# A change to a kernel

A Trainium2 kernel in raw Bass. Each change is traced through the code before it is run; then its result is given, and at the end why.

## The inputs

The reference program's inputs, by name, type and shape:

~~~text
x: float32 [8, 256, 128]
ctx_1024: float32 [8, 64, 128]
L0_attn_W_Q: float32 [16, 64, 128]
L0_attn_W_K: float32 [16, 64, 128]
L0_attn_W_V: float32 [16, 64, 128]
L0_attn_W_O: float32 [16, 128, 64]
L0_xattn_Wq: float32 [128, 128]
L0_xattn_bq: float32 [128]
L0_xattn_Wk: float32 [128, 128]
L0_xattn_bk: float32 [128]
L0_xattn_Wv: float32 [128, 128]
L0_xattn_bv: float32 [128]
L0_xattn_Wo: float32 [128, 128]
L0_xattn_bo: float32 [128]
L0_ffn_router_w: float32 [128, 14]
L0_ffn_rms_w: float32 [14, 128]
L0_ffn_w1: float32 [14, 128, 256]
L0_ffn_w2: float32 [14, 256, 128]
L0_ffn_rms_w_s: float32 [2, 128]
L0_ffn_w1_s: float32 [2, 128, 256]
L0_ffn_w2_s: float32 [2, 256, 128]
L1_attn_W_q: float32 [512, 128]
L1_attn_W_k: float32 [512, 128]
L1_attn_W_v: float32 [128, 128]
L1_attn_W_alpha_w: float32 [512, 128]
L1_attn_W_alpha_b: float32 [512]
L1_attn_W_o: float32 [128, 128]
L1_xattn_Wq: float32 [128, 128]
L1_ffn_router_w: float32 [64, 128]
L1_ffn_e_bias: float32 [64]
L1_ffn_Wg: float32 [64, 128, 64]
L1_ffn_Wu: float32 [64, 128, 64]
L1_ffn_Wd: float32 [64, 64, 128]
L1_ffn_SWg: float32 [128, 128]
L1_ffn_SWu: float32 [128, 128]
L1_ffn_SWd: float32 [128, 128]
~~~

## The kernel

This version passes the check below. Parts that the changes do not touch are left out, as marked.

~~~python
import math
from contextlib import ExitStack
import numpy as np
import concourse.bass as bass
from concourse import mybir
from concourse.alu_op_type import AluOpType as ALU
ACT = mybir.ActivationFunctionType
AX = mybir.AxisListType
F32 = mybir.dt.float32
F32R = mybir.dt.float32r
ds = bass.ds
B, S, D = 8, 256, 128
N = B * S
T = N // 128
SC = 64
CH = 512
NC_ = N // CH
H0, DH = 16, 64
PAIRS = H0 // 2
HX, DX = 16, 8
E0, E0R, HID = 16, 14, 256
H1 = 8
E1, I1, K1 = 64, 64, 8
LN_EPS, RMS_EPS, EPS = 1e-5, 1.1920929e-07, 1e-8
BIG = 1e30
def decoder_program(nc, a, out):
    CTX_PE = {"ck_ready": 1, "cv_ready": 2, "kn_ready": 3, "gt_ready": 4, "g2_ready": 5, "ke_ready": 6, "ve_ready": 7, "kk_ready": 8}
    CTX_ACT = {"ck_exp": 1, "cv_done": 2, "wq_hi": 3, "g2_done": 11, "ke_done": 12, "ve_done": 13, "kk_done": 14}
    CTX_DVE = {"ck_neg": 1, "ck_done": 2, "kn_sum": 3, "gbt_done": 4, "wq_lo": 5, "wr_split": 7}
    CTX_POOL = {"ck_sq": 1, "kn_done": 2}
    ctx = ExitStack()
    sems = {}
    def sem(name):
        if name not in sems:
            sems[name] = ctx.enter_context(nc.semaphore(name))
        return sems[name]
    def sb(name, shape, dt=F32, scope=ctx):
        return scope.enter_context(nc.sbuf_tensor(name, shape, dt))
    with ctx:
        PS = ctx.enter_context(nc.psum_tensor("PS", [128, 8 * CH], F32))
        def bank(n, w=CH, k=1):
            return PS[:, n * CH:n * CH + (k - 1) * CH + w]
        Xp = sb("Xp", [128, (B + 1) * S])
        X = Xp[:, S:].rearrange("p (t d) -> p t d", d=D)
# ... lines 45 to 60 left out
        ctxT = sb("ctxT", [128, B * SC])
# ... lines 62 to 78 left out
        wqe = sb("wqe", [128, 2, 128])
        KK = sb("KK", [128, B * SC])
        vE = sb("vE", [64, B, 128])
# ... lines 82 to 99 left out
        VO = sb("VO", [128, 2, H0, 128], F32, sa)
        P = sb("P", [128, 4, 768], F32, sa)
        PT = sb("PT", [128, 2, 2, 384], F32, sa)
# ... lines 103 to 114 left out
        GBT = sb("GBT", [128, B, 128], F32, cx)
# ... lines 116 to 120 left out
        EQ = sb("EQ", [128, N], F32, sbs)
        RQ = sb("RQ", [128, N], F32, sbs)
        Q = sb("Q", [128, N], F32, sbs)
        SQ = sb("SQ", [128, N], F32, sbs)
        sbs.close()
        sc = ExitStack()
        XS = sb("XS", [128, T, 128], F32, sc)
        LT = sb("LT", [16, N], F32, sc)
# ... lines 129 to 133 left out
        RPL = sb("RPL", [128, T, 8], F32, sc)
        RP = sb("RP", [128, T, 20], F32, sc)
        GI = sb("GI", [128, T, 128], F32R, sc)
        SELT = sb("SELT", [128, N], F32R, sc)
# ... lines 138 to 142 left out
        SG = sb("SG", [128, 2, CH], F32, sc)
        Hf = sb("Hf", [128, 4, CH], F32, sc)
        HH = sb("HH", [128, 4, CH], F32R, sc)
        HL = sb("HL", [128, 4, CH], F32R, sc)
        OT = sb("OT", [128, N], F32, sc)
        sc.close()
        sd = ExitStack()
        VP = sb("VP", [128, N], F32, sd)
        AB64 = sb("AB64", [64, 2, S], F32, sd)
        mb = sb("mb", [64, S + 1], F32, sd)
        db = sb("db", [64, S + 1], F32, sd)
        ea = sb("ea", [64, S], F32, sd)
        eb = sb("eb", [64, S], F32, sd)
        rd = sb("rd", [64, S], F32, sd)
        wu = sb("wu", [64, 2, S], F32, sd)
        WUr = sb("WUr", [128, 2, S], F32R, sd)
        dsel = [sb(f"dsel{k}", [128, H1, 128], F32R, sd) for k in range(2)]
        sd1 = ExitStack()
        QS = sb("QS", [128, 2, CH], F32, sd1)
        PR = sb("PR", [128, 2, CH], F32, sd1)
        ZA = sb("ZA", [128, T, CH], F32, sd1)
        ZR = sb("ZR", [128, T, CH], F32, sd1)
        ABs = sb("ABs", [128, 2, T, H1], F32, sd1)
        ABt = sb("ABt", [128, 2, 2, H1, B], F32, sd1)
        VS = sb("VS", [128, N], F32, sd1)
        sd1.close()
        kTe = sb("kTe", [128, B * SC], F32, sd)
        R = H1 * S
        Wb = [sb(f"Wb{k}", [128, R], F32, sd) for k in range(2)]
        qb = sb("qb", [128, R], F32, sd)
        r0b = [sb(f"r0b{k}", [128, R], F32, sd) for k in range(2)]
        OD = qb
        dfb = [sb(f"dfb{k}", [128, R], F32, sd) for k in range(2)]
        sgb = sb("sgb", [128, R], F32, sd)
        gb = [sb(f"gb{k}", [128, R], F32, sd) for k in range(2)]
        rb = [sb(f"rb{k}", [128, R], F32, sd) for k in range(2)]
        sd.close()
        se = ExitStack()
        XTf = sb("XTf", [128, N], F32, se)
        SE = sb("SE", [128, T, SC], F32, se)
        PE_T = sb("PE_T", [64, N], F32, se)
# ... lines 184 to 187 left out
        FL = sb("FL", [64, N], F32, sf)
        SCo = sb("SCo", [128, T, E1], F32, sf)
        SF = sb("SF", [128, T, E1], F32, sf)
# ... lines 191 to 198 left out
        GS = sb("GS", [128, T, 12], F32, sf)
        F8 = sb("F8", [128, T, 8], F32, sf)
        FR = sb("FR", [128, T, 8], F32, sf)
        GR = sb("GR", [128, T, 12], F32, sf)
        gm = sb("gm", [128, T, 8], F32, sf)
        FM = sb("FM", [128, T, E1], F32, sf)
        FRP = sb("FRP", [128, T, E1], F32, sf)
# ... lines 206 to 213 left out
        FG = sb("FG", [128, 2, CH], F32, sf)
        FU = sb("FU", [128, 2, CH], F32, sf)
        FH = sb("FH", [128, 4, CH], F32, sf)
        FHH = sb("FHH", [128, 4, CH], F32R, sf)
        FHL = sb("FHL", [128, 4, CH], F32R, sf)
        OT1 = sb("OT1", [128, N], F32, sf)
        sf.close()
        NEG = -3e38
        F_STEPS, F_RECIP, F_GROUPS = 40, 2, 23
        SP_GROUPS = ((0, 6), (6, 12), (12, 16))
        block = ctx.enter_context(nc.Block())
        def piece(q):
            r, h = q // 2, q % 2
            return (h * 128, 128) if r == 0 else (256 + h * 256, 256)
        def scores(par, q):
            r, h = q // 2, q % 2
            c = (2 * par + r) * CH + h * (128 if r == 0 else 256)
            return PS[:, c:c + (128 if r == 0 else 256)]
        PTP = bank(4, CH, 2).rearrange("p (a c) -> p a c", a=2)[:, :, 0:384]
        UB, OB = bank(6), bank(7)
        def fold_bank(n):
            return bank(4 + n % 4)
        def cols(start, n):
            return slice(start, start + n) if isinstance(start, int) else ds(start, n)
        def sum_bank(t):
            return bank(4 + t // 4)[:, t % 4 * 128:t % 4 * 128 + 128]
        GATES_EXP, GATES_PLACED = 1, (10, 11, 12, 13)
        GATE_STEPS = 17
        STEPS = 2 * PAIRS
        def tiles(c):
            return range(4 * c, 4 * c + 4)
        def ln_stats(dve, n, c, src=None):
            for t in tiles(c):
                dve.bn_stats(st[:, t, :], src(t) if src else X[:, t, :]).then_inc(sem("ln_st"), 1)
            for t in tiles(c):
                dve.wait_ge(sem("ln_st"), T * n + t + 1)
                last = dve.bn_aggr(mv[:, t, :], st[:, t, :])
            last.then_inc(sem("ln_mv"), 1)
        def ln_factors(pool, n, c):
            cc, k = slice(4 * c, 4 * c + 4), NC_ * n + c + 1
            pool.wait_ge(sem("ln_mv"), k)
            pool.tensor_scalar(ms[:, cc], mv[:, cc, 1], LN_EPS, None, ALU.add).then_inc(sem("ln_ms"), 1)
            pool.tensor_scalar(nm[:, cc], mv[:, cc, 0], -1.0, None, ALU.mult).then_inc(sem("ln_ms"), 1)
            pool.wait_ge(sem("ln_ms"), 2 * k)
            pool.tensor_tensor(rs[:, cc], ms[:, cc], neghalf[:, cc], ALU.pow).then_inc(sem("ln_rs"), 1)
            pool.wait_ge(sem("ln_rs"), k)
            pool.tensor_tensor(nb[:, cc], nm[:, cc], rs[:, cc], ALU.mult).then_inc(sem("ln_nb"), 1)
        def ln_norm(act, n, c, src=None):
            act.wait_ge(sem("ln_nb"), NC_ * n + c + 1)
            for t in tiles(c):
                act.activation(X[:, t, :], src(t) if src else X[:, t, :], ACT.Identity, scale=rs[:, t:t + 1],
                               bias=nb[:, t:t + 1]).then_inc(sem("ln_x"), 1)
        def ln_transpose(pe, n, c, src=None, ready=None):
            for t in tiles(c):
                pe.wait_ge(sem(ready or "ln_x"), t + 1 if ready else T * n + t + 1)
                last = pe.transpose(bank(c)[:, t % 4 * 128:t % 4 * 128 + 128], (src or X)[:, t, :], ident[:, :])
            last.then_inc(sem("ln_T"), 1)
        def ln_hi(act, n, c):
            act.wait_ge(sem("ln_T"), NC_ * n + c + 1)
            act.activation(XTh[:, c * CH:c * CH + CH], bank(c), ACT.Copy).then_inc(sem("ln_hi"), 1)
        def ln_lo(dve, n, c):
            dve.wait_ge(sem("ln_hi"), NC_ * n + c + 1)
            dve.tensor_tensor(XTl[:, c * CH:c * CH + CH], bank(c), XTh[:, c * CH:c * CH + CH].bitcast(F32),
                              ALU.subtract).then_inc(sem("ln_lo"), 1)
        def in_turn(first, second, behind):
            for c in range(NC_ + behind):
                if c < NC_:
                    first(c)
                if c >= behind:
                    second(c - behind)
        @block.sync
        def _(sp):
            sp.dma_start(ctxT[:, :], a["ctxT"]).then_inc(sem("ctx_in"), 16)
# ... lines 287 to 296 left out
                sp.dma_start(dst[tuple([slice(None)] * len(dst.shape))], a[name]).then_inc(sem("l1_in"), 16)
# ... lines 298 to 339 left out
            def divide(g, k):
                slot, par = (k - 1) % 4, (k - 1) % 2
                pool.wait_ge(sem("rl_done"), g + 1)
                for r, w in ((0, 128), (1, 256)):
                    v = P[:, slot, 256 * r:256 * r + 2 * w].rearrange("p (h c) -> p h c", h=2)
                    f = rl[:, par, 2 * r:2 * r + 2].rearrange("p (h o) -> p h o", o=1).to_broadcast([128, 2, w])
                    last = pool.tensor_tensor(v, v, f, ALU.mult)
                last.then_inc(sem("norm_done"), 1)
# ... lines 348 to 398 left out
            pool.wait_ge(sem("vp_done"), 2 * NC_)
# ... lines 400 to 404 left out
            def floor_terms(g, par):
                pool.wait_ge(sem("sgn_done"), g + 1)
                pool.wait_ge(sem("abs_done"), g + 1)
                pool.tensor_tensor(dfb[par][:, :], dfb[par][:, :], sgb[:, :], ALU.mult).then_inc(sem("signed_done"), 1)
                pool.wait_ge(sem("signed_done"), g + 2)
                pool.wait_ge(sem("scan2_done"), g + 1)
                later = lambda x: x[:, :].rearrange("p (h t) -> p h t", h=H1)[:, :, 1:]
                pool.tensor_tensor(later(gb[par]), later(dfb[par]), later(r0b[par]), ALU.add).then_inc(sem("floor_done"), 1)
# ... lines 413 to 443 left out
            def shared_rest(c):
                pool.wait_ge(sem("sh_hh"), c + 1)
                if c >= 2:
                    pool.wait_ge(sem("sh_down"), c - 1)
                pool.tensor_tensor(FHL[:, c % 2, :], FH[:, c % 2, :], FHH[:, c % 2, :].bitcast(F32), ALU.subtract).then_inc(sem("sh_hl"), 1)
# ... lines 449 to 476 left out
        def _(act):
            act.wait_ge(sem("ctx_pe"), CTX_PE["ck_ready"])
            act.activation(ce[:, :, :], bank(0).rearrange("p (a d) -> p a d", a=4), ACT.Exp).then_inc(sem("ctx_act"), 1)
            act.wait_ge(sem("ctx_pe"), CTX_PE["cv_ready"])
            act.activation(cv[:, :, :], bank(1).rearrange("p (a d) -> p a d", a=4), ACT.Copy).then_inc(sem("ctx_act"), 1)
            act.activation(wqh[:, :], wx[:, 3, :], ACT.Copy).then_inc(sem("ctx_act"), 1)
# ... lines 483 to 486 left out
            def split_x(b, slot):
                act.activation(xh[slot][:, :], xall[:, ds(b * S, S)] if not isinstance(b, int) else xall[:, b * S:b * S + S],
                               ACT.Copy).then_inc(sem("xh_done"), 1)
# ... lines 490 to 493 left out
            act.wait_ge(sem("ctx_pe"), CTX_PE["g2_ready"])
            for b in range(B):
                src = bank(2 + b % 2)[:, b // 2 * 128:b // 2 * 128 + 128]
                act.activation(G2[:, b, :], src, ACT.Copy, scale=kn[:, b:b + 1]).then_inc(sem("ctx_act"), 1)
            def exps(g, k):
                par, slot = (k - 1) % 2, (k - 1) % 4
                for q in range(4):
                    c, w = piece(q)
                    act.wait_ge(sem("masked"), g * 4 + q + 1)
                    last = act.activation(P[:, slot, c:c + w], P[:, slot, c:c + w], ACT.Exp, scale=-1.0,
                                          bias=mn[:, par, q:q + 1], accum_out=ls[:, par, q:q + 1])
                last.then_inc(sem("exp_done"), 1)
            with act.Fori(0, B // 2) as i:
                for k in range(STEPS):
                    g = i * STEPS + k
                    act.wait_ge(sem("u_ready"), g + 1)
                    act.activation(Uh[:, :], UB, ACT.Copy).then_inc(sem("u_hi"), 1)
                    exps(g, k)
                    act.wait_ge(sem("vo_ready"), g + 1)
                    t, q4 = k % 2, k % 8 // 2
                    act.activation(VO[:, t, 4 * q4:4 * q4 + 4, :], UB, ACT.Copy).then_inc(sem("vo_done"), 1)
                    if k in (4, 12):
                        split_x(i * 2 + (1 if k == 4 else 2), 1 if k == 4 else 0)
# ... lines 517 to 521 left out
            for c in range(NC_):
                act.wait_ge(sem("q_norm"), c + 1)
                act.activation(RQ[:, c * CH:c * CH + CH], bank(c), ACT.Ln, scale=float(DX)).then_inc(sem("q_ln"), 1)
            for c in range(NC_):
                act.wait_ge(sem("q_ln"), c + 1)
                act.activation(RQ[:, c * CH:c * CH + CH], RQ[:, c * CH:c * CH + CH], ACT.Exp, scale=-0.5).then_inc(sem("q_inv"), 1)
            def norm_and_scale(c):
                ln_norm(act, 1, c)
                act.wait_ge(sem("rms"), 4 * c + 4)
                for t in tiles(c):
                    act.wait_ge(sem("ln_x"), T + t + 1)
                    act.activation(XS[:, t, :], X[:, t, :], ACT.Copy, scale=rs2[:, t:t + 1]).then_inc(sem("xs_done"), 1)
            in_turn(norm_and_scale, lambda c: ln_hi(act, 1, c), 1)
            for c in range(NC_):
                act.wait_ge(sem("router_T"), c + 1)
                act.activation(LT[:, c * CH:c * CH + CH], bank(4 + c)[0:16, :], ACT.Copy).then_inc(sem("router_out"), 1)
            def gates_out(c):
                act.wait_ge(sem("gates_T"), c + 1)
                act.activation(SELT[:, c * CH:c * CH + CH], bank(4 + c % 2), ACT.Copy).then_inc(sem("gates_out"), 1)
            def round_h(U, k):
                act.wait_ge(sem("h_done"), U + 2)
                act.activation(HH[:, (k - 1) % 4, :], Hf[:, (k - 1) % 4, :], ACT.Copy).then_inc(sem("hh_done"), 1)
            def silu_unit(U, k):
                act.wait_ge(sem("h_done"), U + 1)
                act.wait_ge(sem("up_ready"), U + 1)
                act.activation(SG[:, k % 2, :], bank(6 + k % 2), ACT.Silu).then_inc(sem("sg_done"), 1)
# ... lines 548 to 561 left out
            for c in range(NC_):
                act.wait_ge(sem("down_done"), E0 * 8 + 3 + 16)
                act.activation(OT[:, c * CH:c * CH + CH], bank(c), ACT.Copy).then_inc(sem("sums_out"), 1)
            in_turn(lambda c: ln_norm(act, 2, c, sum_bank), lambda c: ln_hi(act, 2, c), 1)
            for first, end in SP_GROUPS:
                for t in range(first, end):
                    act.wait_ge(sem("dq_ready"), t + 1)
                    if t >= 2:
                        act.wait_ge(sem("pr_done"), t - 1)
                    act.activation(QS[:, t % 2, :], bank(4 + t % 2), ACT.Copy).then_inc(sem("qs_done"), 1)
                    act.wait_ge(sem("dz_ready"), t + 1)
                    act.activation(ZA[:, t, :], bank(6 + t % 2), ACT.Abs).then_inc(sem("z_abs"), 1)
                    act.wait_ge(sem("z_abs"), t + 1)
                    act.activation(ZA[:, t, :], ZA[:, t, :], ACT.Exp, scale=-1.0).then_inc(sem("z_exp"), 1)
                for t in range(first, end):
                    act.wait_ge(sem("z_exp"), t + 1)
                    act.activation(ZA[:, t, :], ZA[:, t, :], ACT.Ln, bias=1.0).then_inc(sem("z_ln"), 1)
            act.wait_ge(sem("ctx_pe"), CTX_PE["ke_ready"])
            act.activation(kTe[:, :], bank(4), ACT.Copy).then_inc(sem("ctx_act"), 1)
            act.wait_ge(sem("ctx_pe"), CTX_PE["ve_ready"])
            act.activation(vE[:, :, :], bank(5, CH, 2)[0:64, :].rearrange("p (b d) -> p b d", b=B), ACT.Copy).then_inc(sem("ctx_act"), 1)
            act.wait_ge(sem("ctx_pe"), CTX_PE["kk_ready"])
            act.activation(KK[:, :], bank(7), ACT.Copy, scale=1.0 / math.sqrt(D)).then_inc(sem("ctx_act"), 1)
            act.wait_ge(sem("ea_arg"), 1)
            act.activation(ea[:, :], ea[:, :], ACT.Exp).then_inc(sem("e_ab"), 1)
            act.activation(eb[:, :], eb[:, :], ACT.Exp).then_inc(sem("e_ab"), 1)
            def head_selector(b, slot):
                src = (sel2[:, ds(b, 64)] if not isinstance(b, int) else sel2[:, b:b + 64]).bitcast(F32)
                act.activation(dsel[slot][:, :, :], src.rearrange("p (h k) -> p h k", k=B)[:, :, 0:1].to_broadcast([128, H1, 128]),
                               ACT.Copy).then_inc(sem("dsel_done"), 1)
            head_selector(0, 0)
            act.wait_ge(sem("w_copied"), 2)
            with act.Fori(0, B // 2) as i:
                for k in range(2):
                    g = i * 2 + k
                    act.wait_ge(sem("scan2_done"), g + 1)
                    for r in range(4):
                        act.wait_ge(sem("w_bc"), g * 4 + r + 1)
                        act.activation(Wb[k][:, r * CH:r * CH + CH], bank(4 + r % 2), ACT.Copy).then_inc(sem("w_copied"), 1)
                    act.wait_ge(sem("u_bc"), g * 4 + 1)
                    head_selector(g + 1, 1 - k)
# ... lines 603 to 607 left out
            def sum_out(c):
                act.wait_ge(sem("y1_done"), 2 * c + 5)
                act.activation(OD[:, c * CH:c * CH + CH], bank(c), ACT.Copy).then_inc(sem("sums_out"), 1)
            act.wait_ge(sem("diff_done"), B + 1)
            for c in range(3):
# ... lines 613 to 616 left out
            def transposed(c):
                act.wait_ge(sem("ln_T"), 3 * NC_ + c + 1)
                act.activation(XTf[:, c * CH:c * CH + CH], bank(c), ACT.Copy).then_inc(sem("ln_hi"), 1)
            transposed(0)
            ln_norm(act, 3, 3, sum_bank)
# ... lines 622 to 626 left out
            for c in range(NC_):
                act.wait_ge(sem("e_T"), c + 1)
                act.activation(PE_T[:, c * CH:c * CH + CH], bank(c)[0:64, :], ACT.Copy).then_inc(sem("e_pt"), 1)
            in_turn(lambda c: ln_norm(act, 4, c), lambda c: ln_hi(act, 4, c), 1)
            for c in range(NC_):
                act.wait_ge(sem("router_T"), NC_ + c + 1)
                act.activation(FL[:, c * CH:c * CH + CH], bank(4 + c)[0:64, :], ACT.Copy).then_inc(sem("router_out"), 1)
                if c % 2:
                    h = c // 2
                    act.wait_ge(sem("logits_T"), h + 2)
                    act.activation(SCo[:, 8 * h:8 * h + 8, :], bank(4 + h).rearrange("p (t e) -> p t e", e=E1), ACT.Exp,
                                   scale=-1.0).then_inc(sem("f_exp"), 1)
            for c in range(NC_):
                act.wait_ge(sem("sh_g"), c + 1)
# ... lines 641 to 644 left out
                if c >= 2:
                    act.wait_ge(sem("sh_down"), c - 1)
                act.activation(FHH[:, c % 2, :], FH[:, c % 2, :], ACT.Copy).then_inc(sem("sh_hh"), 1)
            for h in range(2):
                act.wait_ge(sem("f_step"), F_STEPS - 1 + h)
                act.activation(GI1[:, 8 * h:8 * h + 8, 0:64], FM[:, 8 * h:8 * h + 8, :], ACT.Copy).then_inc(sem("f_hi"), 1)
            for c in range(NC_):
                act.wait_ge(sem("gates_T"), NC_ + c + 1)
                act.activation(SELT1[:, c * CH:c * CH + CH], bank(4 + c), ACT.Copy).then_inc(sem("gates_out"), 1)
            def round_f(U, k):
                act.wait_ge(sem("fh_done"), U + 1)
                act.activation(FHH[:, (k - 1) % 4, :], FH[:, (k - 1) % 4, :], ACT.Copy).then_inc(sem("fhh_done"), 1)
            act.wait_ge(sem("sh_down"), NC_)
            with act.Fori(0, E1 // 4) as i:
                for k in range(8):
                    U = i * 8 + k
# ... lines 661 to 666 left out
            for c in range(NC_):
                act.activation(OT1[:, c * CH:c * CH + CH], bank(c), ACT.Copy).then_inc(sem("sums_out"), 1)
            for c in range(NC_):
                ln_norm(act, 5, c, sum_bank)
        @block.vector
        def _(dve):
# ... lines 673 to 675 left out
            dve.tensor_reduce(halfones[:, :], ident[:, :].rearrange("p (a c) -> p a c", a=2), AX.X, ALU.add).then_inc(sem("halves"), 1)
            dve.wait_ge(sem("ctx_act"), CTX_ACT["ck_exp"])
            dve.tensor_scalar(ce[:, :, :], ce[:, :, :], 1.0, -1.0, ALU.min, ALU.add).then_inc(sem("ctx_dve"), 1)
            dve.wait_ge(sem("ctx_dve"), CTX_DVE["ck_neg"])
            dve.tensor_tensor(ck[:, :, :], bank(0).rearrange("p (a d) -> p a d", a=4), ce[:, :, :], ALU.max).then_inc(sem("ctx_dve"), 1)
            def fold_rest(n):
                dve.wait_ge(sem("fold_hi"), n + 1)
                cols = slice(n % 4 * CH, n % 4 * CH + CH)
                hi, lo = (NVh, NVl) if n < 4 else (Mh, Ml)
                dve.scalar_tensor_tensor(lo[:, cols], fold_bank(n), 1.0 if n < 4 else -1.0 / math.sqrt(DH),
                                         hi[:, cols].bitcast(F32), ALU.mult, ALU.subtract).then_inc(sem("fold_lo"), 1)
            dve.wait_ge(sem("ctx_pe"), CTX_PE["kn_ready"])
            dve.tensor_scalar(kn[:, :], bank(2, B), float(S), None, ALU.mult).then_inc(sem("ctx_dve"), 1)
            for n in range(4):
                fold_rest(n)
            dve.wait_ge(sem("ctx_pe"), CTX_PE["gt_ready"])
            dve.tensor_tensor(GBT[:, :, :], bank(0, CH, 2).rearrange("p (b d) -> p b d", b=B),
                              blockones[:, :].rearrange("p (o d) -> p o d", o=1).to_broadcast([128, B, 128]),
# ... lines 694 to 696 left out
            def split_x(b, slot):
                dve.tensor_tensor(xl[slot][:, :], xall[:, ds(b * S, S)] if not isinstance(b, int) else xall[:, b * S:b * S + S],
                                  xh[slot][:, :].bitcast(F32), ALU.subtract).then_inc(sem("xl_done"), 1)
# ... lines 700 to 702 left out
            dve.wait_ge(sem("fold_lo"), 8)
            dve.memset(bank(7), 0.0).then_inc(sem("acc_free"), 1)
            dve.wait_ge(sem("ctx_act"), CTX_ACT["g2_done"])
            dve.memset(bank(2, CH, 2), 0.0).then_inc(sem("s_ready"), 1)
            dve.wait_ge(sem("ctx_act"), CTX_ACT["wq_hi"])
            dve.tensor_tensor(wql[:, :], wx[:, 3, :], wqh[:, :].bitcast(F32), ALU.subtract).then_inc(sem("ctx_dve"), 1)
            dve.wait_ge(sem("wr_in"), 16)
# ... lines 710 to 714 left out
            def mask_and_max(g, k):
                par, slot = (k - 1) % 2, (k - 1) % 4
                dve.wait_ge(sem("s_ready"), g + 1)
                dve.memset(scratch[:, 5:6], 0.0)
                for q in range(4):
                    c, w = piece(q)
                    dve.tensor_tensor_reduce(out=P[:, slot, c:c + w], in0=scores(par, q), in1=cmask[:, 256 - w:256],
                                             scale=1.0, scalar=3e38, op0=ALU.add, op1=ALU.min,
                                             accum_out=mn[:, par, q:q + 1]).then_inc(sem("masked"), 1)
            def invert(g, k):
                par = (k - 1) % 2
                dve.wait_ge(sem("exp_done"), g + 1)
                dve.reciprocal(rl[:, par, :], ls[:, par, :]).then_inc(sem("rl_done"), 1)
            def copy_pt(g, k):
                dve.wait_ge(sem("t_ready"), g + 1)
                dve.tensor_copy(PT[:, k % 2, :, :], PTP).then_inc(sem("pt_done"), 1)
            def add_out(b, g):
                dve.wait_ge(sem("pv_done"), g + 1)
                x = Xp[:, ds(b * S, S)] if not isinstance(b, int) else Xp[:, b * S:b * S + S]
                dve.tensor_tensor(x, x, OB[:, 0:256], ALU.add).then_inc(sem("acc_free"), 1)
            with dve.Fori(0, B // 2) as i:
                for k in range(STEPS):
# ... lines 737 to 740 left out
                    copy_pt(g, k)
                    if k in (2, 10):
                        add_out(i * 2 + k // 8, g)
                    invert(g, k)
                    if k in (4, 12):
                        dve.wait_ge(sem("xh_done"), i * 2 + (2 if k == 4 else 3))
                        split_x(i * 2 + (1 if k == 4 else 2), 1 if k == 4 else 0)
            G = B * PAIRS
            mask_and_max(G, 0)
            copy_pt(G, 0)
            invert(G, 0)
            copy_pt(G + 1, 1)
            add_out(B, G + 2)
            dve.wait_ge(sem("acc_free"), B + 2)
            in_turn(lambda c: ln_stats(dve, 0, c), lambda c: ln_lo(dve, 0, c), 2)
            for c in range(NC_):
                cc = slice(c * CH, c * CH + CH)
                dve.wait_ge(sem("q_exp"), c + 1)
                dve.tensor_scalar(EQ[:, cc], EQ[:, cc], 1.0, -1.0, ALU.min, ALU.add).then_inc(sem("q_neg"), 1)
                dve.wait_ge(sem("q_neg"), c + 1)
                dve.scalar_tensor_tensor(Q[:, cc], bank(4 + c), bq[:, 0:1], EQ[:, cc], ALU.add, ALU.max).then_inc(sem("q_elu"), 1)
            dve.memset(tiny[:, :], 1e-37)
            dve.memset(abr[:, :].bitcast(F32), 0.0).then_inc(sem("wr1"), 1)
            dve.memset(onesr[:, :].bitcast(F32), 1.0).then_inc(sem("l1_split"), 1)
            dve.wait_ge(sem("l1_in"), 16 * 7)
            dve.memset(wr1h[:, :].bitcast(F32), 0.0).then_inc(sem("wr1"), 1)
            dve.memset(wr1l[:, :].bitcast(F32), 0.0).then_inc(sem("wr1"), 1)
# ... lines 768 to 783 left out
            def add_bank(c, b):
                x = Xp[:, S + c * CH:S + c * CH + CH]
                dve.tensor_tensor(x, x, bank(b), ALU.add).then_inc(sem("x_added"), 1)
            def add_query_out(c):
                dve.wait_ge(sem("b_out"), c + 1)
                add_bank(c, 4 + c)
                dve.wait_ge(sem("x_added"), c + 1)
                ln_stats(dve, 1, c)
# ... lines 792 to 856 left out
            def rest_h(U, k):
                dve.wait_ge(sem("hh_done"), U + 1)
                dve.tensor_tensor(HL[:, (k - 1) % 4, :], Hf[:, (k - 1) % 4, :], HH[:, (k - 1) % 4, :].bitcast(F32),
                                  ALU.subtract).then_inc(sem("hl_done"), 1)
# ... lines 861 to 868 left out
            with dve.Fori(1, E0 // 2) as i:
                for k in range(16):
                    U = i * 16 + k
# ... lines 872 to 877 left out
            def sums_stats(c):
                dve.wait_ge(sem("sums_T"), c + 1)
                ln_stats(dve, 2, c, sum_bank)
            in_turn(sums_stats, lambda c: ln_lo(dve, 2, c), 2)
            def softplus_sums(first, end):
                dve.wait_ge(sem("z_sp"), end)
                dve.tensor_reduce(ABs[:, 0, first:end, :].rearrange("p t h -> p (t h)"),
                                  ZR[:, first:end, :].rearrange("p t (h d) -> p (t h) d", h=H1), AX.X, ALU.add).then_inc(sem("ab_sums"), 1)
            def signed_values(c):
                cc = slice(c * CH, c * CH + CH)
                dve.wait_ge(sem("dv_ready"), c + 1)
                dve.tensor_scalar(VS[:, cc], bank(c % 2), 0.0, 2 * EPS, ALU.is_ge, ALU.mult).then_inc(sem("vp_done"), 1)
                dve.wait_ge(sem("vp_done"), 2 * c + 1)
                dve.scalar_tensor_tensor(VP[:, cc], bank(c % 2), EPS, VS[:, cc], ALU.subtract, ALU.add).then_inc(sem("vp_done"), 1)
            for t in range(T):
                p = t % 2
                dve.wait_ge(sem("qs_done"), t + 1)
                dve.wait_ge(sem("dk_ready"), t + 1)
                dve.tensor_tensor(PR[:, p, :], bank(2 + p), QS[:, p, :], ALU.mult).then_inc(sem("pr_done"), 1)
                dve.wait_ge(sem("z_abs"), t + 1)
                dve.tensor_scalar(ZR[:, t, :], bank(6 + p), 0.0, None, ALU.max).then_inc(sem("z_pos"), 1)
                dve.wait_ge(sem("pr_done"), t + 1)
# ... lines 900 to 941 left out
            def last_scan(g, par):
                dve.wait_ge(sem("floor_done"), g + 2)
                dve.wait_ge(sem("y1_done"), g + 1)
                dve.tensor_tensor_scan(rb[1 - par][:, :], Wb[1 - par][:, :], gb[1 - par][:, :], 0.0, ALU.mult, ALU.add).then_inc(sem("scan2_done"), 1)
# ... lines 946 to 969 left out
            def sums_stats(c):
                dve.wait_ge(sem("sums_T"), NC_ + c + 1)
                ln_stats(dve, 3, c, sum_bank)
# ... lines 973 to 976 left out
            def masked_scores(h):
                sc_ = bank(4 + h).rearrange("p (b r s) -> p b r s", b=B // 2, r=2)
                sev = SE[:, 8 * h:8 * h + 8, :].rearrange("p (b r) s -> p b r s", r=2)
                dve.wait_ge(sem("es_ready"), 2 * h + 2)
                dve.tensor_tensor(sev[:, :, 0, :], sc_[:, :, 0, :], cmask[:, 128:192].rearrange("p (o s) -> p o s", o=1)
                                  .to_broadcast([128, B // 2, SC]), ALU.subtract).then_inc(sem("es_step"), 1)
                dve.tensor_copy(sev[:, :, 1, :], sc_[:, :, 1, :]).then_inc(sem("es_step"), 1)
            def row_reduce(h, after, op):
                tt = slice(8 * h, 8 * h + 8)
                dve.wait_ge(sem("es_step"), after)
                dve.tensor_reduce(em[:, tt], SE[:, tt, :], AX.X, op).then_inc(sem("es_step"), 1)
            def less_maximum(h, after):
                tt = slice(8 * h, 8 * h + 8)
                dve.wait_ge(sem("es_step"), after)
                dve.tensor_tensor(SE[:, tt, :], SE[:, tt, :], em[:, tt].rearrange("p (t o) -> p t o", o=1).to_broadcast([128, 8, SC]),
                                  ALU.subtract).then_inc(sem("es_step"), 1)
# ... lines 993 to 1016 left out
            def step(ops, pool_steps=0):
                for h in range(2):
                    if pool_steps:
                        dve.wait_ge(sem("f_pool"), pool_steps + h)
                    else:
                        dve.wait_ge(sem("f_step"), last_step[h])
                    tt = slice(8 * h, 8 * h + 8)
                    last = [op(tt) for op in ops][-1]
                    last.then_inc(sem("f_step"), 1)
                    count[0] += 1
                    last_step[h] = count[0]
            def by_tile(op):
                return lambda tt: [op(t) for t in range(tt.start, tt.stop)][-1]
            def shared_hidden(c):
                dve.wait_ge(sem("sh_u"), c + 1)
                dve.wait_ge(sem("sh_sg"), c + 1)
                if c >= 2:
                    dve.wait_ge(sem("sh_hl"), c - 1)
                    dve.wait_ge(sem("sh_hh"), c - 1)
                dve.tensor_tensor(FH[:, c % 2, :], FG[:, c % 2, :], bank(7), ALU.mult).then_inc(sem("sh_h"), 1)
# ... lines 1037 to 1074 left out
            def rest_f(U, k):
                dve.wait_ge(sem("fhh_done"), U + 1)
                dve.tensor_tensor(FHL[:, (k - 1) % 4, :], FH[:, (k - 1) % 4, :], FHH[:, (k - 1) % 4, :].bitcast(F32),
                                  ALU.subtract).then_inc(sem("fhl_done"), 1)
# ... lines 1079 to 1081 left out
            with dve.Fori(0, E1 // 4) as i:
                for k in range(8):
                    U = i * 8 + k
# ... lines 1085 to 1096 left out
        def _(pe):
            def mm3(dst, l, r, start=True, stop=True, skip=False):
                pe.matmul(dst, l[0], r[0], start=start, stop=False, skip_group_check=skip)
                pe.matmul(dst, l[0], r[1], start=False, stop=False, skip_group_check=skip)
                return pe.matmul(dst, l[1], r[0], start=False, stop=stop, skip_group_check=skip)
            def fold(n):
                pe.wait_ge(sem("w_vo_in" if n < 4 else "w_qk_in"), 32)
                if n >= 4:
                    pe.wait_ge(sem("fold_lo"), n - 3)
                l, r = (w64["v"], w64["o"]) if n < 4 else (w64["q"], w64["k"])
                for h in range(4):
                    last = pe.matmul(fold_bank(n)[:, h * 128:h * 128 + 128], l[:, n % 4 * 4 + h, :], r[:, n % 4 * 4 + h, :],
                                     start=True, stop=True)
                last.then_inc(sem("fold"), 1)
# ... lines 1111 to 1117 left out
                last.then_inc(sem("ctx_pe"), 1)
# ... lines 1119 to 1124 left out
            last.then_inc(sem("ctx_pe"), 1)
            pe.wait_ge(sem("ctx_dve"), CTX_DVE["ck_done"])
            pe.wait_ge(sem("ctx_act"), CTX_ACT["cv_done"])
# ... lines 1128 to 1131 left out
            last.then_inc(sem("ctx_pe"), 1)
# ... lines 1133 to 1139 left out
            last.then_inc(sem("ctx_pe"), 1)
            def project_u(g, k):
                b, p = k // PAIRS, k % PAIRS
                for h in range(2):
                    w = slice((2 * p + h) * 128, (2 * p + h) * 128 + 128)
                    last = mm3(UB[:, h * S:h * S + S], (Mh[:, w], Ml[:, w]), (xh[b][:, :], xl[b][:, :]))
                last.then_inc(sem("u_ready"), 1)
            def transposes(g, k):
                slot = (k - 2) % 4
                pe.wait_ge(sem("norm_done"), g + 1)
                pe.wait_ge(sem("pt_done"), g + 1)
                for h in range(2):
                    for j, c in enumerate((h * 128, 256 + h * 256, 384 + h * 256)):
                        last = pe.transpose(bank(4 + h)[:, j * 128:j * 128 + 128], P[:, slot, c:c + 128], ident[:, :])
                last.then_inc(sem("t_ready"), 1)
            def weighted_sums(g, k, turn=None):
                p, par = (k - 3) % PAIRS, (k - 3) % 2
                pe.wait_ge(sem("pt_done"), g + 1)
                if p == 0:
                    pe.wait_ge(sem("acc_free"), turn * 2 + k // PAIRS + 2)
                for h in range(2):
                    for dst, blk, half in ((0, 0, 0), (128, 1, 0), (128, 2, 1)):
                        first = p == 0 and h == 0 and dst == 0
                        last = pe.matmul(OB[:, dst:dst + 128], PT[:, par, h, blk * 128:blk * 128 + 128],
                                         VO[:, half, 2 * p + h, :], start=first, stop=(p == PAIRS - 1 and h == 1),
                                         skip_group_check=True)
                last.then_inc(sem("pv_done"), 1)
            pe.wait_ge(sem("fold_lo"), 8)
            pe.wait_ge(sem("consts"), 5)
            pe.wait_ge(sem("acc_free"), 1)
            with pe.Fori(0, B // 2) as i:
                for k in range(STEPS):
# ... lines 1172 to 1194 left out
            def project_query(c):
                cc = slice(c * CH, c * CH + CH)
                pe.wait_ge(sem("ln_lo"), c + 1)
                mm3(bank(4 + c), (wqh[:, :], wql[:, :]), (XTh[:, cc], XTl[:, cc])).then_inc(sem("q_ready"), 1)
            pe.wait_ge(sem("ctx_dve"), CTX_DVE["wq_lo"])
            in_turn(lambda c: ln_transpose(pe, 0, c), project_query, 2)
            for c in range(NC_):
                pe.wait_ge(sem("q_sq"), c + 1)
                pe.matmul(bank(c), blockones[:, :], SQ[:, c * CH:c * CH + CH], start=True, stop=True).then_inc(sem("q_norm"), 1)
            for c in range(NC_):
                pe.wait_ge(sem("q_done"), c + 1)
# ... lines 1206 to 1210 left out
            def gate_logits(c):
                cc = slice(c * CH, c * CH + CH)
                pe.wait_ge(sem("ln_lo"), NC_ + c + 1)
                pe.wait_ge(sem("x_added"), c + 1)
                mm3(bank(4 + c), (wrh[:, :], wrl[:, :]), (XTh[:, cc], XTl[:, cc])).then_inc(sem("router_T"), 1)
            pe.wait_ge(sem("ctx_dve"), CTX_DVE["wr_split"])
            in_turn(lambda c: ln_transpose(pe, 1, c, XS, "xs_done"), gate_logits, 2)
            for t in range(T):
                pe.wait_ge(sem("router_out"), t // 4 + 1)
                last = pe.transpose(bank(4)[:, t * 16:t * 16 + 16], LT[:, t * 128:t * 128 + 128], ident[0:16, 0:16])
            last.then_inc(sem("logits_T"), 1)
            def gates_back(c):
                pe.wait_ge(sem("gates_split"), 1)
                if c >= 2:
                    pe.wait_ge(sem("gates_out"), c - 1)
                for t in tiles(c):
                    last = pe.transpose(bank(4 + c % 2)[:, t % 4 * 128:t % 4 * 128 + 128], GI[:, t, :].bitcast(F32), ident[:, :])
                last.then_inc(sem("gates_T"), 1)
            def residual(done):
                for t in range(T):
                    pe.matmul(bank(t // 4)[:, t % 4 * 128:t % 4 * 128 + 128], X[:, t, :], ident[:, :],
                              start=t % 4 == 0, stop=True, skip_group_check=True)
            residual(None)
            def down(U, k):
                s, c, n = (k - 3) // 8 % 2, (k - 3) // 2 % 4, (k - 3) % 2
                w = slice(HID + n * 128, HID + n * 128 + 128)
                pe.wait_ge(sem("hl_done"), U + 1)
                return mm3(bank(c), (W0h[s][:, w], W0l[s][:, w]), (HH[:, (k - 3) % 4, :], HL[:, (k - 3) % 4, :]),
                           start=False, skip=True).then_inc(sem("down_done"), 1)
            def up_unit(i, k):
                s, c, n = k // 8, k // 2 % 4, k % 2
                if k % 8 == 0:
                    pe.wait_ge(sem("w_sel"), i * 2 + s + 1)
                    pe.wait_ge(sem("w_split"), i * 2 + s + 3)
                pe.wait_ge(sem("sg_done"), i * 16 + k + 1)
                w, cc = slice(n * 128, n * 128 + 128), slice(c * CH, c * CH + CH)
                mm3(bank(6 + n), (W0h[s][:, w], W0l[s][:, w]), (XTh[:, cc], XTl[:, cc])).then_inc(sem("up_ready"), 1)
# ... lines 1248 to 1254 left out
            with pe.Fori(1, E0 // 2) as i:
                for k in range(16):
# ... lines 1257 to 1259 left out
                    if n == 0:
                        pe.matmul(bank(4 + c % 2), esel[s][:, :], SELT[:, c * CH:c * CH + CH], start=True, stop=True).then_inc(sem("gb_ready"), 1)
            for k in range(3):
                down(E0 * 8 + k, k)
# ... lines 1264 to 1271 left out
            for t in range(T):
                p, tok = t % 2, slice(t * 128, t * 128 + 128)
                pe.wait_ge(sem("ln_lo"), 2 * NC_ + max(t // 4 + 1, 3 + p if t < 2 else 0))
                for n, (b0, what, free) in enumerate(((4, "dq_ready", "qs_done"), (2, "dk_ready", "pr_done"),
                                                      (6, "dz_ready", "z_pos"))):
                    if t >= 2:
                        pe.wait_ge(sem(free), t - 1)
                    w = slice(n * CH, n * CH + CH)
                    if n == 2:
                        pe.matmul(bank(b0 + p), onesr[:, :], abr[:, :], start=True, stop=False)
                    mm3(bank(b0 + p), (XTh[:, tok], XTl[:, tok]), (wdh[:, w], wdl[:, w]), start=n < 2).then_inc(sem(what), 1)
                if t % 4 == 3:
                    c = t // 4
                    cc = slice(c * CH, c * CH + CH)
                    w = slice(3 * CH, 3 * CH + 128)
                    if c >= 2:
                        pe.wait_ge(sem("vp_done"), 2 * c - 2)
                    mm3(bank(c % 2), (wdh[:, w], wdl[:, w]), (XTh[:, cc], XTl[:, cc])).then_inc(sem("dv_ready"), 1)
            pe.wait_ge(sem("pr_done"), T)
            pe.wait_ge(sem("z_pos"), T)
            pe.wait_ge(sem("vp_done"), 2 * NC_)
            residual(None)
            pe.wait_ge(sem("l1_in"), 16 * 7)
            pe.matmul(bank(4), wqe[:, 0, :], ctxT[:, :], start=True, stop=True).then_inc(sem("ctx_pe"), 1)
            for b in range(B):
                last = pe.matmul(bank(5 + b // 4)[0:64, b % 4 * 128:b % 4 * 128 + 128], ctxT[:, b * SC:b * SC + SC], wqe[:, 0, :],
                                 start=True, stop=True)
            last.then_inc(sem("ctx_pe"), 1)
            pe.wait_ge(sem("ctx_act"), CTX_ACT["ke_done"])
            pe.matmul(bank(7), wqe[:, 1, :], kTe[:, :], start=True, stop=True).then_inc(sem("ctx_pe"), 1)
            for n in (1, 0):
                pe.wait_ge(sem("ab_placed"), 4 - 2 * n)
                for r in range(2):
                    last = pe.transpose(bank(4)[0:64, n * S + r * 128:n * S + r * 128 + 128],
                                        ABt[:, r, n, :, :].rearrange("p h b -> p (h b)"), ident[:, :])
            last.then_inc(sem("ab_T"), 1)
            def product(base, src, w, done):
                for h in range(H1):
                    last = pe.matmul(PS[:, cols(base, S)], w[:, :], src[:, h * S:h * S + S],
                                     start=False, stop=h == H1 - 1, skip_group_check=True)
                last.then_inc(sem(done), 1)
            def states_product(g, par):
                pe.wait_ge(sem("scan1_done"), g + 1)
                product(g * S - S, r0b[1 - par], wo1, "y0_done")
            def floors_product(g, par):
                pe.wait_ge(sem("scan2_done"), g + 1)
                product(g * S - 2 * S, rb[par], wo1e, "y1_done")
            def weights_out(i, k):
                g = i * 2 + k
                pe.wait_ge(sem("dsel_done"), g + 1)
                for r in range(4):
                    pe.wait_ge(sem("w_copied"), g * 4 + r + 1)
                    for h in range(2):
                        last = pe.matmul(bank(4 + r % 2)[:, h * S:h * S + S], dsel[k][:, 2 * r + h, :], WUr[:, 0, :], start=True, stop=True)
                    last.then_inc(sem("w_bc"), 1)
                    pe.wait_ge(sem("qr_done"), g * 4 + r + 1)
                    for h in range(2):
                        last = pe.matmul(bank(6 + r % 2)[:, h * S:h * S + S], dsel[k][:, 2 * r + h, :], WUr[:, 1, :], start=True, stop=True)
                    last.then_inc(sem("u_bc"), 1)
            def sums_back(c):
                pe.wait_ge(sem("sums_out"), NC_ + c + 1)
                for t in tiles(c):
                    last = pe.transpose(sum_bank(t), OD[:, t * 128:t * 128 + 128], ident[:, :])
                last.then_inc(sem("sums_T"), 1)
            pe.wait_ge(sem("wu_done"), 1)
            pe.wait_ge(sem("ab_in"), 1)
            pe.wait_ge(sem("ctx_act"), CTX_ACT["kk_done"])
            weights_out(0, 0)
            weights_out(0, 1)
# ... lines 1341 to 1354 left out
            def context_scores(c):
                pe.wait_ge(sem("ln_hi"), 3 * NC_ + c + 1)
                for t in tiles(c):
                    b = t // 2
                    last = pe.matmul(bank(4 + t // 8)[:, t % 8 * SC:t % 8 * SC + SC], XTf[:, t * 128:t * 128 + 128],
                                     KK[:, b * SC:b * SC + SC], start=True, stop=True)
                last.then_inc(sem("es_ready"), 1)
# ... lines 1362 to 1373 left out
            def router_logits(c):
                cc = slice(c * CH, c * CH + CH)
                pe.wait_ge(sem("ln_lo"), 3 * NC_ + c + 1)
                mm3(bank(4 + c), (wr1h[:, :], wr1l[:, :]), (XTh[:, cc], XTl[:, cc])).then_inc(sem("router_T"), 1)
            def logits_by_token(h):
                pe.wait_ge(sem("router_out"), NC_ + 2 * h + 2)
                for t in range(8 * h, 8 * h + 8):
                    last = pe.transpose(bank(4 + h)[:, t % 8 * E1:t % 8 * E1 + E1], FL[:, t * 128:t * 128 + 128], ident[0:64, 0:64])
                last.then_inc(sem("logits_T"), 1)
            def router_step(c):
                router_logits(c)
                if c % 2:
                    logits_by_token(c // 2)
            in_turn(lambda c: ln_transpose(pe, 4, c), router_step, 2)
            residual(None)
            def shared_down(c):
                pe.wait_ge(sem("sh_hl"), c + 1)
                mm3(bank(c), (wshh[:, 256:384], wshl[:, 256:384]), (FHH[:, c % 2, :], FHL[:, c % 2, :]),
                    start=False, skip=True).then_inc(sem("sh_down"), 1)
            for c in range(NC_):
                cc = slice(c * CH, c * CH + CH)
                if c:
                    pe.wait_ge(sem("sh_sg"), c)
                mm3(bank(6), (wshh[:, 0:128], wshl[:, 0:128]), (XTh[:, cc], XTl[:, cc])).then_inc(sem("sh_g"), 1)
                if c:
                    pe.wait_ge(sem("sh_h"), c)
                mm3(bank(7), (wshh[:, 128:256], wshl[:, 128:256]), (XTh[:, cc], XTl[:, cc])).then_inc(sem("sh_u"), 1)
# ... lines 1401 to 1410 left out
            def f_down(U, k):
                s, c = (k - 2) // 4 % 2, (k - 2) % 4
                pe.wait_ge(sem("fhl_done"), U + 1)
                mm3(bank(c), (W3h[s][:, 256:384], W3l[s][:, 256:384]), (FHH[:, (k - 2) % 4, :], FHL[:, (k - 2) % 4, :]),
                    start=False, skip=True).then_inc(sem("fdown_done"), 1)
            with pe.Fori(0, E1 // 4) as i:
                for k in range(8):
                    s, c = k // 4, k % 4
                    cc = slice(c * CH, c * CH + CH)
                    U = i * 8 + k
# ... lines 1421 to 1428 left out
                    pe.wait_ge(sem("fh_done"), U + 1)
                    pe.matmul(bank(7), fsel[s][:, :, :].rearrange("p e i -> p (e i)"), SELT1[:, cc], start=True, stop=True).then_inc(sem("fgb_ready"), 1)
            for k in range(2):
                f_down(E1 * 2 + k, k)
# ... lines 1433 to 1460 left out
def kernel(**inputs):
    import concourse.bacc as bacc
    from concourse.bass_utils import run_bass_kernel_spmd
    nc = bacc.Bacc("TRN2", target_bir_lowering=False, num_devices=1)
    arrays = host_layout({k: np.asarray(v) for k, v in inputs.items()})
    drams = {k: nc.dram_tensor("in_" + k, m.shape, mybir.dt.from_np(m.dtype), kind="ExternalInput").ap()
             for k, m in arrays.items()}
    out = nc.dram_tensor("out", (128, T, D), F32, kind="ExternalOutput").ap()
    decoder_program(nc, drams, out)
    got = run_bass_kernel_spmd(nc, [{"in_" + k: m for k, m in arrays.items()}], core_ids=[0])
    return got.results[0]["out"].transpose(1, 0, 2).reshape(B, S, D)
~~~

## The check

Each version is built for the chip and then run in the instruction-level simulator with its race detector on. The run must end, and the outputs must be finite and agree with the reference within bounds. A version can fail by a data race, a semaphore race, a deadlock, NaN or inf, wrong values, a read of memory that it has not written, or a refusal by the build. The simulator fills memory that was never written with NaN and refuses most reads of bytes that still belong to an earlier tile. The race detector takes semaphore waits and drains, with what follows from them, as order. Queue order serves between TensorE's matmuls and transposes, except in the row-tile case below; on another engine it does not order a compute instruction's write after an earlier compute instruction's read, whatever the distance. It also counts as data races, when nothing orders them, two engines on one PSUM bank and 32-partition quadrant, reads included; two matmuls from different row tiles of one tiling mode into one bank and quadrant; and two Pool instructions in which different Q7 cores both read or both write the same 16 partitions, the cores being counted from each operand's start partition. A wait on an engine's compute instruction covers its earlier compute instructions. Most reads of SBUF or PSUM bytes last written under another tensor's name are refused, padding included.

## Change 1, to the kernel above

~~~diff
--- before.py
+++ after.py
@@ -579,9 +579,9 @@
             act.wait_ge(sem("ctx_pe"), CTX_PE["ke_ready"])
             act.activation(kTe[:, :], bank(4), ACT.Copy).then_inc(sem("ctx_act"), 1)
             act.wait_ge(sem("ctx_pe"), CTX_PE["ve_ready"])
-            act.activation(vE[:, :, :], bank(5, CH, 2)[0:64, :].rearrange("p (b d) -> p b d", b=B), ACT.Copy).then_inc(sem("ctx_act"), 1)
+            act.activation(vE[:, :, :], bank(6, CH, 2)[0:64, :].rearrange("p (b d) -> p b d", b=B), ACT.Copy).then_inc(sem("ctx_act"), 1)
             act.wait_ge(sem("ctx_pe"), CTX_PE["kk_ready"])
-            act.activation(KK[:, :], bank(7), ACT.Copy, scale=1.0 / math.sqrt(D)).then_inc(sem("ctx_act"), 1)
+            act.activation(KK[:, :], bank(5), ACT.Copy, scale=1.0 / math.sqrt(D)).then_inc(sem("ctx_act"), 1)
             act.wait_ge(sem("ea_arg"), 1)
             act.activation(ea[:, :], ea[:, :], ACT.Exp).then_inc(sem("e_ab"), 1)
             act.activation(eb[:, :], eb[:, :], ACT.Exp).then_inc(sem("e_ab"), 1)
@@ -1226,11 +1226,11 @@
                 for t in tiles(c):
                     last = pe.transpose(bank(4 + c % 2)[:, t % 4 * 128:t % 4 * 128 + 128], GI[:, t, :].bitcast(F32), ident[:, :])
                 last.then_inc(sem("gates_T"), 1)
-            def residual(done):
+            def residual():
                 for t in range(T):
                     pe.matmul(bank(t // 4)[:, t % 4 * 128:t % 4 * 128 + 128], X[:, t, :], ident[:, :],
                               start=t % 4 == 0, stop=True, skip_group_check=True)
-            residual(None)
+            residual()
             def down(U, k):
                 s, c, n = (k - 3) // 8 % 2, (k - 3) // 2 % 4, (k - 3) % 2
                 w = slice(HID + n * 128, HID + n * 128 + 128)
@@ -1287,24 +1287,25 @@
                     if c >= 2:
                         pe.wait_ge(sem("vp_done"), 2 * c - 2)
                     mm3(bank(c % 2), (wdh[:, w], wdl[:, w]), (XTh[:, cc], XTl[:, cc])).then_inc(sem("dv_ready"), 1)
-            pe.wait_ge(sem("pr_done"), T)
+            pe.wait_ge(sem("l1_in"), 16 * 7)
+            pe.wait_ge(sem("qs_done"), T)
+            pe.matmul(bank(4), wqe[:, 0, :], ctxT[:, :], start=True, stop=True).then_inc(sem("ctx_pe"), 1)
             pe.wait_ge(sem("z_pos"), T)
-            pe.wait_ge(sem("vp_done"), 2 * NC_)
-            residual(None)
-            pe.wait_ge(sem("l1_in"), 16 * 7)
-            pe.matmul(bank(4), wqe[:, 0, :], ctxT[:, :], start=True, stop=True).then_inc(sem("ctx_pe"), 1)
             for b in range(B):
-                last = pe.matmul(bank(5 + b // 4)[0:64, b % 4 * 128:b % 4 * 128 + 128], ctxT[:, b * SC:b * SC + SC], wqe[:, 0, :],
+                last = pe.matmul(bank(6 + b // 4)[0:64, b % 4 * 128:b % 4 * 128 + 128], ctxT[:, b * SC:b * SC + SC], wqe[:, 0, :],
                                  start=True, stop=True)
             last.then_inc(sem("ctx_pe"), 1)
             pe.wait_ge(sem("ctx_act"), CTX_ACT["ke_done"])
-            pe.matmul(bank(7), wqe[:, 1, :], kTe[:, :], start=True, stop=True).then_inc(sem("ctx_pe"), 1)
+            pe.matmul(bank(5), wqe[:, 1, :], kTe[:, :], start=True, stop=True).then_inc(sem("ctx_pe"), 1)
             for n in (1, 0):
                 pe.wait_ge(sem("ab_placed"), 4 - 2 * n)
                 for r in range(2):
                     last = pe.transpose(bank(4)[0:64, n * S + r * 128:n * S + r * 128 + 128],
                                         ABt[:, r, n, :, :].rearrange("p h b -> p (h b)"), ident[:, :])
             last.then_inc(sem("ab_T"), 1)
+            pe.wait_ge(sem("pr_done"), T)
+            pe.wait_ge(sem("vp_done"), 2 * NC_)
+            residual()
             def product(base, src, w, done):
                 for h in range(H1):
                     last = pe.matmul(PS[:, cols(base, S)], w[:, :], src[:, h * S:h * S + S],
@@ -1385,7 +1386,7 @@
                 if c % 2:
                     logits_by_token(c // 2)
             in_turn(lambda c: ln_transpose(pe, 4, c), router_step, 2)
-            residual(None)
+            residual()
             def shared_down(c):
                 pe.wait_ge(sem("sh_hl"), c + 1)
                 mm3(bank(c), (wshh[:, 256:384], wshl[:, 256:384]), (FHH[:, c % 2, :], FHL[:, c % 2, :]),
~~~

### Trace

1. Hunks in order.
   - ACT: the `vE` copy reads `bank(6, CH, 2)` instead of banks 5-6. The `KK` copy reads bank 5 instead of bank 7.
   - PE: `residual(done)` loses its unused argument, and its first call follows suit.
   - PE after the t loop: the waits on `pr_done` T and `vp_done` 2*NC_ and the call to `residual` move below `ab_T`. A new wait `qs_done` T guards the `ke` matmul into bank 4. `z_pos` T now stands before the `vE` matmuls (banks 6, 7). The `KK` matmul goes to bank 5.
   - PE: the last `residual` call loses its argument.

2. Do producers and consumers agree on banks?
   - `bank(6 + b // 4)[0:64, ...]` gives bank 6 for b=0..3 and bank 7 for b=4..7. ACT reads `bank(6, CH, 2)[0:64, :]`, columns 3072..4095, viewed as 8 by 128. All of it is written.
   - `KK` is written and read in bank 5, and `kTe` in bank 4.
   - `ctx_pe` still rises 6 (`ke`), 7 (`ve`), 8 (`kk`), matching `CTX_PE`. `ctx_act` still rises 12, 13, 14.
   - The operands are fp32 matmuls from SBUF into single banks, which is legal.

3. Are the previous users of banks 4-7 finished?
   - Last trips: t=14 uses bank 4 (dq), 2 (dk), 6 (dz), and t=15 uses 5, 3, 7.
   - Banks 4 and 5 are read only by ACT's `QS` copy. `qs_done` reaches 16 after t=15, so the wait covers both banks.
   - Banks 6 and 7 are read by ACT's Abs (`z_abs`) and by DVE's `ZR` (`z_pos`). DVE executes `dve.wait_ge(sem("z_abs"), t + 1)` before `ZR` at t, so `z_pos` 16 carries `z_abs` 16. The `vE` matmuls are behind both readers.
   - The bank 5 matmul for `KK` comes after `qs_done` 16 and `ke_done` 12, so it is clear.

4. Do the transposes into bank 4 meet ACT's `kTe` read? PE waits `CTX_ACT["ke_done"]` = 12 before `KK`, and the transposes follow it. They are ordered after that read. `ab_placed` is counted in unprinted lines. The printed inputs to that chain come from `ZR` sums and `PR`, neither of which needs the residual, so the move shows no cycle.

5. Does the moved residual meet old readers? It writes banks 0-3. `pr_done` 16 covers DVE's reads of banks 2 and 3, and `vp_done` 8 covers banks 0 and 1. X was normalised by `ln_norm(act, 2, ...)`, whose values PE already transposed. `product` comes after `residual` on the PE queue, so its `start=False` additions land on the residual's values. TensorE matmuls complete in program order by the Trainium skill's "TensorE: Matmul & The Clock Gate".

6. Does `weights_out` meet the relocated context reads? It writes banks 4/5 and 6/7. PE waits `kk_done` = 14 first, and on ACT's queue that also covers the `vE` copy (13) and the `kTe` copy (12). Bank 5's `KK` read and banks 6/7's `vE` read are closed.

7. The removed order also guarded SBUF. Before the change `ctx_pe` 6 came after `pr_done` 16, `z_pos` 16 and `vp_done` 8. Now it comes after `qs_done` 16 and `l1_in` only. What does ACT write on `ctx_pe` 6? `act.activation(kTe[:, :], bank(4), ACT.Copy)`. Where does `kTe` lie?
   - `QS = sb("QS", [128, 2, CH], F32, sd1)` is the first tensor of `sd1`, 4096 bytes per partition. Slot 0 is bytes 0..2047 and slot 1 is bytes 2048..4095 from its base.
   - `sd1.close()` is followed at once by `kTe = sb("kTe", [128, B * SC], F32, sd)`, 512 fp32 = 2048 bytes. With the scope freed, it takes the same base.
   - So `kTe` covers exactly `QS[:, 0, :]`.

8. Who last reads `QS[:, 0, :]`? DVE does at t=14: `dve.tensor_tensor(PR[:, p, :], bank(2 + p), QS[:, p, :], ALU.mult)` with p=0, raising `pr_done` to 15. Is that read ordered before ACT's `kTe` write? Each path, with numbers:
   - ACT itself: at t=15 it waits `pr_done` >= 14, which covers t=0..13. It never waits for 15.
   - ACT through `dq_ready` 16: PE waited `qs_done` >= 14, which is ACT's own work.
   - ACT through `dz_ready` 16: PE's t=15 waited `qs_done` 14, `pr_done` 14 and `z_pos` 14. `z_pos` 14 is DVE's `ZR` at t=13, which precedes `PR` of t=14.
   - PE's c=3 `dv` matmul waits `vp_done` >= 2*3-2 = 4, which is c=1 on DVE. The place where `signed_values` is called is not printed. Its c=1 run needs only `dv_ready` 2, given after t=7, and the printed lines do not put it behind `PR` 14.
   - ACT's `z_abs`, `z_exp` and `z_ln` waits at that place are on its own increments.
   - PE before the `ke` matmul: `qs_done` 16. ACT's copy at t=15 needs `pr_done` 14 only.

9. Could `z_pos` 16 or the later `pr_done` 16 close it? Both stand after the matmul that raises `ctx_pe` to 6. ACT's `kTe` copy waits for 6 only. With DVE held just before `PR` at t=14, PE may still issue t=15, since its waits need 14. ACT may finish t=15, run Exp and Ln, and pass `ctx_pe` 6. It then overwrites `QS[:, 0, :]`. Nothing orders the DVE read and the ACT write, so this is a write-after-read hazard between two engines.

10. Would a lucky schedule hide it? ACT's remaining Exp and Ln passes probably leave DVE time to finish, so values may come out right. The race detector, however, takes only waits and drains, with what follows from them, as order, and none was found. The unprinted DVE lines could add waits on DVE but could not make ACT wait, since ACT's and PE's lines here are printed whole.

11. Other overlays: `vE` and `KK` are allocated in `ctx` before `sd1` opens and stay allocated, so their writes meet no `sd1` reader. `Wb[0]` begins after `kTe`, and its copy waits on `w_bc`, which PE issues after the moved `pr_done` 16 wait.

12. Weighing: the PSUM moves, counts and residual placement all close. The `kTe` write over `QS` slot 0 against DVE's t=14 read has lost its only order, and it lacks that order on every schedule. The forecast is a data race.

Verdict before the run: it fails with a data race (chance of passing: 6 in 100).

### Result

The version failed with a data race.

~~~text
RaceCondition: Single-core race (core 0)
WRITE(kTe) without proper synchronization with prior op READ(QS) which is DVE instruction #1314, but this WRITE is only synchronized with DVE instructions through #1311.
Prior Instruction I-2901 : DVE TensorTensor wait:S[dk_ready]>=15 out=[dt.float32@PR_set:[[1024, 128], [1, 512]]] in=[dt.float32@PS_set+1024:[[4096, 128], [1, 512]], dt.float32@QS_set:[[1024, 128], [1, 512]]] op=AluOpType.mult  update:S[pr_done]++1
Current Instruction I-1663 : ACT Activation wait:S[ctx_pe]>=6 out=[dt.float32@kTe_set:[[512, 128], [1, 512]]] in=[dt.float32@PS_set+2048:[[4096, 128], [1, 512]], 0, 1, 0] func=ActivationFunctionType.Copy  update:S[ctx_act]++1
~~~

## Trying a fix

Steps 7 to 9 hold: I-1663, ACT's `kTe` copy at `ctx_pe` 6, overwrites `QS` slot 0, which I-2901, DVE #1314 (`dk_ready` 15, hence t=14), reads. ACT is ordered only through #1311. The copy needs `pr_done`; waiting on ACT leaves the early matmuls alone.

~~~diff
--- before.py
+++ after.py
@@ -577,4 +577,5 @@
                     act.wait_ge(sem("z_exp"), t + 1)
                     act.activation(ZA[:, t, :], ZA[:, t, :], ACT.Ln, bias=1.0).then_inc(sem("z_ln"), 1)
+            act.wait_ge(sem("pr_done"), T)
             act.wait_ge(sem("ctx_pe"), CTX_PE["ke_ready"])
             act.activation(kTe[:, :], bank(4), ACT.Copy).then_inc(sem("ctx_act"), 1)
~~~

`pr_done` reaches T=16 after the t=15 product, so both slots of `QS` are read before `kTe` is written. Those products need only `qs_done` and `dk_ready` 16, both raised earlier, so no cycle appears and no count changes. PE waits for `ke_done` before the moved residual, so the order carries on. The remaining risk is an unprinted Pool or DVE line that relied on the old residual position. Chance of passing: 88 in 100.

The patched version passed the check.

The run confirms that the race on `kTe` is gone and that the new wait completes; the patched version was not run on a chip. The patch cures the fault and gives up the overlap of the copy with DVE's last products. `T - 1` would do for slot 0, and a PE wait before the `ke` matmul would also serve. The forecast's "need only" is false: `dve.wait_ge(sem("z_abs"), t + 1)` at t=14 also precedes the t=15 product.

## Why change 1 failed

The deciding rule is the checker's: only semaphore waits and drains, with what follows from them, order two engines. Before the change, PE's `pe.wait_ge(sem("pr_done"), T)` stood ahead of the matmul that releases the copy, so ACT inherited that order without a wait of its own.

On a chip the hazard is real. The Trainium skill's "Trainium Architecture — The Big Picture" says unsynced concurrent access to the same memory is a real hazard. Whether ACT's Exp and Ln work would hide it in time is not run.

The trace in hindsight. The forecast of a data race was right, by the right cause. Steps 7 and 8 decide the case, and they hold but for one detail: step 8 names a wait of ACT on `z_ln`, while the printed ACT lines only raise that semaphore. No path changes by it. Step 10 goes too far in saying that the unprinted DVE lines could not make ACT wait: a `signed_values(1)` call placed after `PR` at t=14 would have ordered ACT behind that read, through PE's wait for `vp_done` >= 4 before the `ke` matmul. Step 8 left the place of that call open, and the result settles it, since order stopped short of the read. Step 4 rested on left-out lines for the `ab_placed` chain. The patched version keeps the moved waits and `residual()` and ends, so that order has no deadlock in the simulator.

To carry over. When a matmul is moved ahead of a wait, check what its consumer on another engine writes: the removed wait may have been the only order against earlier readers of those bytes. If the tensor was allocated after a scope closed and lies on bytes of the scope's tensors, those readers include the readers of these bytes through the scope's tensors.
